# A change to a kernel

A Trainium2 kernel in raw Bass. Each change is traced through the code before it is run; then its result is given, and at the end why.

## The inputs

The reference program's inputs, by name, type and shape:

~~~text
L0_attn_query: float32 [16, 1024, 512]
L0_attn_key_param: float32 [1, 32, 512]
L0_attn_Wq: float32 [512, 512]
L0_attn_bq: float32 [512]
L0_attn_Wk: float32 [512, 512]
L0_attn_bk: float32 [512]
L0_attn_Wv: float32 [512, 512]
L0_attn_bv: float32 [512]
L0_attn_Wo: float32 [512, 512]
L0_attn_bo: float32 [512]
L0_ffn_Win: float32 [512, 64]
L0_ffn_bin_: float32 [64]
L0_ffn_W1: float32 [64, 16]
L0_ffn_b1: float32 [64, 16]
L0_ffn_W2: float32 [64, 16]
L0_ffn_b2: float32 [64]
L0_ffn_Wout: float32 [64, 512]
L0_ffn_bout: float32 [512]
~~~

## The kernel

This version passes the check below. Parts that the changes do not touch are left out, as marked.

~~~python
from contextlib import ExitStack
import concourse.bass as bass
from concourse import mybir
F32 = mybir.dt.float32
F32R = mybir.dt.float32r
BF16 = mybir.dt.bfloat16
I32 = mybir.dt.int32
ALU = mybir.AluOpType
ACT = mybir.ActivationFunctionType
AX = mybir.AxisListType
P = 128
GROUP = 4
UNROLL = 16
LOWEST = -3.0e38
EPS = 1e-5
# ... lines 16 to 24 left out
LAG_WO = 23
LAG_NORM1 = 24
LAG_Y = 25
LAG_YT = 26
LAG_S = 27
LAG_HINGE = 30
LAG_SPLIT = 34
LAG_OUT = 34
LAG_NORM2 = 35
LAG_FINAL = 36
FILL = 3
def build_kernel(nc, query, key_param, Wq, bq, Wk, bk, Wv, bv, Wo, bo,
                 Win, bin_, W1, b1, W2, b2, Wout, bout, out):
    B, L, D = query.shape
    S = key_param.shape[1]
    M, INNER = W1.shape
    HD = Wq.shape[1]
    E = 32
    H = HD // E
    C = D // P
    TILES = B * L // P
    KH = M * INNER // P
    HPC = P // S
# ... lines 48 to 50 left out
    HALF = L // H
# ... lines 52 to 55 left out
    with ExitStack() as ctx:
        def sb(name, shape, dt=F32):
            return ctx.enter_context(nc.sbuf_tensor(name, shape, dt))
        def sem(name):
            return ctx.enter_context(nc.semaphore(name))
        XR, YR, OR, UR, HR = 4, 16, 4, 8, 2
# ... lines 62 to 70 left out
        u_flat = u_sb[:].rearrange("p a h g s -> p (a h g s)")
        above = sb("above", [P, D])
        side = sb("side", [P, D], BF16)
        unread = sb("unread", [P, D], BF16)
# ... lines 75 to 87 left out
        sum1 = sb("sum1", [P, 2])
        minus_mean1 = sb("minus_mean1", [P, 2])
        shift_sq1 = sb("shift_sq1", [P, 2])
        var1 = sb("var1", [P, 2])
        ve1 = sb("ve1", [P, 1])
        rstd1 = sb("rstd1", [P, 2])
        shift1 = sb("shift1", [P, 2])
        y_sb = sb("y_sb", [P, YR, D])
        yT = sb("yT", [P, C, P])
        s_sb = sb("s_sb", [P, 2, GROUP * P])
        hinge = sb("hinge", [P, HR, GROUP * P])
        acc = sb("acc", [P, GROUP * P])
        both = sb("both", [P, GROUP * P])
        split = sb("split", [P, GROUP * P], F32R)
        sum2 = sb("sum2", [P, 2])
        minus_mean2 = sb("minus_mean2", [P, 2])
        shift_sq2 = sb("shift_sq2", [P, 2])
        var2 = sb("var2", [P, 2])
        ve2 = sb("ve2", [P, 1])
        rstd2 = sb("rstd2", [P, 2])
        shift2 = sb("shift2", [P, 2])
        o_sb = sb("o_sb", [P, OR, D])
        A_hi = sb("A_hi", [P, C, D], F32R)
        A_lo = sb("A_lo", [P, C, D], F32R)
# ... lines 112 to 118 left out
        Win_sb = sb("Win_sb", [P, C, P])
        Wout_hi = sb("Wout_hi", [P, D], F32R)
        Wout_lo = sb("Wout_lo", [P, D], F32R)
        second = sb("second", [P, GROUP * P], F32R)
        bin_sb = sb("bin_sb", [P, 1])
        w1c = sb("w1c", [P, KH])
        b1c = sb("b1c", [P, KH])
        w2c = sb("w2c", [P, KH])
        b2c = sb("b2c", [P, 1])
        ident = sb("ident", [P, P])
        go_on = sb("go_on", [P, H, TOP])
        rank_inv = sb("rank_inv", [P, S])
        minus_half = sb("minus_half", [P, 1])
        eps = sb("eps", [P, 1])
        per_row = sb("per_row", [P, 1])
# ... lines 134 to 140 stand in the diff
            hinge[0:S, 0, :], hinge[0:1, 1, :], s_sb[0:1, 1, :])
        Wout_sb = s_sb[:, 0, :]
        bout_row = o_sb[0:1, 2, :]
        rounded = split[0:1, :]
# ... lines 145 to 150 left out
        xT_ps, z_ps, uT_ps, o_ps, ys_ps, f_ps = (
            banks[0], [banks[1], banks[2]], banks[3], [banks[4], banks[5]], banks[6], banks[7])
# ... lines 153 to 155 left out
        s_xT, s_xhi, s_xlo = sem("s_xT"), sem("s_xhi"), sem("s_xlo")
        s_score, s_top, s_cum, s_cand, s_tau = sem("s_score"), sem("s_top"), sem("s_cum"), sem("s_cand"), sem("s_tau")
        s_u1, s_above, s_side, s_sums, s_sumc, s_twice, s_inv, s_step = (
            sem("s_u1"), sem("s_above"), sem("s_side"), sem("s_sums"), sem("s_sumc"), sem("s_twice"),
            sem("s_inv"), sem("s_step"))
# ... lines 161 to 163 left out
        s_u, s_uT, s_p, s_o = sem("s_u"), sem("s_uT"), sem("s_p"), sem("s_o")
# ... lines 165 to 168 left out
        s_xr = [sem(f"s_xr{i}") for i in range(YR)]
        s_r1, s_mean1, s_var1, s_ve1, s_rstd1, s_shift1 = (
            sem("s_r1"), sem("s_mean1"), sem("s_var1"), sem("s_ve1"), sem("s_rstd1"), sem("s_shift1"))
        s_y, s_yT, s_yTc, s_s = sem("s_y"), sem("s_yT"), sem("s_yTc"), sem("s_s")
        s_sc = sem("s_sc")
        s_hinge, s_acc = sem("s_hinge"), sem("s_acc")
        s_high, s_ones = sem("s_high"), sem("s_ones")
# ... lines 176 to 220 stand in the diff
        def pair_place(turn, i):
            return (turn + i // UNROLL) % 2 * (H * C * P)
        def turns_of(turn, j, lag, ring):
            return turn * (UNROLL // ring) + (j - lag) // ring
# ... lines 225 to 241 left out
        def group_of(turn, i):
            return turn * (UNROLL // GROUP) + i // GROUP
# ... lines 244 to 247 left out
        def _(sp):
# ... lines 249 to 280 left out
            def slot(turn, j):
# ... lines 282 to 309 left out
                if in_range(turn, j, LAG_XB):
# ... lines 311 to 314 left out
                    halves = [x_rows[turn + i // H, i % H, half] for half in range(2)]
                    if not isinstance(turn, int) or base + i >= YR:
                        sp.wait_ge(s_final, base + i - YR + 1)
                    for half in range(2):
                        sp.dma_start(y_sb[half * HALF:(half + 1) * HALF, i % YR, :], halves[half]).then_inc(
                            s_xr[i % YR], 16)
# ... lines 321 to 331 stand in the diff
        def _(pool):
            nc.gpsimd.memset(b2c[:], 0.0).then_inc(s_zero, 1)
            nc.gpsimd.memset(ident[:], 0.0).then_inc(s_const, 1)
# ... lines 335 to 359 left out
            def mean(t0, par, s_rows, total, s_mean, minus_mean, shift_sq, s_shift):
                if not isinstance(t0, int) or t0 >= 3:
                    pool.wait_ge(s_shift, t0 - 2)
                pool.wait_ge(s_rows, t0)
                nc.gpsimd.tensor_tensor(shift_sq[:, par:par + 1], total[:, par:par + 1], per_row_sq[:],
                                        ALU.mult).then_inc(s_mean, 1)
                nc.gpsimd.tensor_tensor(minus_mean[:, par:par + 1], total[:, par:par + 1], per_row[:],
                                        ALU.mult).then_inc(s_mean, 1)
            def norm(t0, par, s_var, var, s_ve, ve, s_mean, minus_mean, s_rstd, rstd, s_shift, shift, s_used):
                if not isinstance(t0, int) or t0 >= 2:
                    pool.wait_ge(s_rstd, t0 - 1)
                pool.wait_ge(s_var, t0)
                nc.gpsimd.tensor_tensor(ve[:], var[:, par:par + 1], eps[:], ALU.add).then_inc(s_ve, 1)
                if not isinstance(t0, int) or t0 >= 3:
                    pool.wait_ge(s_used, t0 - 2)
                    pool.wait_ge(s_shift, t0 - 2)
                pool.wait_ge(s_ve, t0)
                nc.gpsimd.tensor_tensor(rstd[:, par:par + 1], ve[:], minus_half[:], ALU.pow).then_inc(s_rstd, 1)
                pool.wait_ge(s_mean, 2 * t0)
                pool.wait_ge(s_rstd, t0)
                nc.gpsimd.tensor_tensor(shift[:, par:par + 1], minus_mean[:, par:par + 1], rstd[:, par:par + 1],
                                        ALU.mult).then_inc(s_shift, 1)
# ... lines 382 to 386 left out
            def slot(turn, j):
                base = turn * UNROLL
                if in_range(turn, j, LAG_Y):
                    i = j - LAG_Y
                    norm(base + i + 1, i % 2, s_var1, var1, s_ve1, ve1, s_mean1, minus_mean1, s_rstd1, rstd1,
                         s_shift1, shift1, s_y)
                if in_range(turn, j, LAG_FINAL):
                    i = j - LAG_FINAL
                    norm(base + i + 1, i % 2, s_var2, var2, s_ve2, ve2, s_mean2, minus_mean2, s_rstd2, rstd2,
# ... lines 396 to 404 stand in the diff
                    nc.gpsimd.tensor_tensor(split[M:P, :], both[0:M, :], split[0:M, :].bitcast(F32),
                                            ALU.subtract).then_inc(s_lo, 1)
                    pool.wait_ge(s_lo, lead // GROUP + 1)
                if in_range(turn, j, LAG_NORM1):
                    i = j - LAG_NORM1
                    mean(base + i + 1, i % 2, s_r1, sum1, s_mean1, minus_mean1, shift_sq1, s_shift1)
                if in_range(turn, j, LAG_NORM2):
                    i = j - LAG_NORM2
                    mean(base + i + 1, i % 2, s_r2, sum2, s_mean2, minus_mean2, shift_sq2, s_shift2)
                if in_range(turn, j, LAG_STEP) and pool_steps(turn, j):
                    i = j - LAG_STEP
                    pool.wait_ge(s_step, base + i + 1)
                    if not isinstance(base, int) or base + i >= UR:
                        pool.wait_ge(s_uT, base + (i - i % GROUP) - UR + GROUP)
                    nc.gpsimd.tensor_tensor(u_of(i), by_head(u_raw[:, i % 2, :]), spread(step[:]),
                                            ALU.subtract).then_inc(s_u, 1)
                if in_range(turn, j, LAG_SIDE):
                    i = j - LAG_SIDE
# ... lines 423 to 428 stand in the diff
            return banks[4] if n == len(STEPS) - 1 else banks[n % 8]
        def done(name):
            return max(i for i, (n, _) in enumerate(STEPS) if n == name) + 1
        @block.tensor
        def _(pe):
            pe.wait_ge(s_wkeys, 16 * KEY_LOADS)
            pe.wait_ge(s_const, CONSTS)
            for n, (name, c) in enumerate(STEPS):
# ... lines 437 to 458 left out
                else:
                    if c == 0:
                        pe.wait_ge(s_sev, done("WqT"))
                    for k in range(C):
                        mm = nc.tensor.matmul(ps[:, k * P:(k + 1) * P], WqT[:, k, here], K_blk[:, k, :],
                                              start=True, stop=True)
                mm.then_inc(s_smm, 1)
            def three_pass(ps, hi, lo, w_hi, w_lo, start):
                for c in range(C):
                    nc.tensor.matmul(ps[:], hi[:, c, :], w_hi[:, c, :], start=start and c == 0, stop=False)
# ... lines 469 to 474 stand in the diff
                    if b == 0:
                        pe.wait_ge(s_checked, group_of(turn, lead) + 1)
                    if not isinstance(turn, int) or base + lead + b >= 1:
                        pe.wait_ge(s_p, base + lead + b)
                    for a in range(HPC):
                        mm = nc.tensor.transpose(
# ... lines 481 to 483 left out
            def slot(turn, j):
# ... lines 485 to 504 left out
                if in_range(turn, j, LAG_X):
                    i = j - LAG_X
                    pe.wait_ge(s_x[i % XR], 16 * (turns_of(turn, j, LAG_X, XR) + 1))
                    if not isinstance(turn, int) or base + i >= 1:
                        pe.wait_ge(s_xhi, base + i)
                        pe.wait_ge(s_xlo, base + i)
                    for c in range(C):
                        mm = nc.tensor.transpose(xT_ps[:, c * P:(c + 1) * P], x_sb[:, i % XR, c * P:(c + 1) * P],
# ... lines 513 to 528 stand in the diff
                    if i % UNROLL == 0:
                        pe.wait_ge(s_p, base + i + UNROLL)
                    if isinstance(turn, int) and base + i == 0:
                        pe.wait_ge(s_Gev, PIECES)
                    pe.wait_ge(s_G[i % GR], 16 * (turns_of(turn, j, LAG_WO, GR) + 1))
                    if not isinstance(turn, int) or base + i >= 2:
                        pe.wait_ge(s_r1, base + i - 1)
                    for c in range(C):
                        mm = nc.tensor.matmul(o_ps[i % 2][:],
                                              pT[:, bass.ds(pair_place(turn, i) + (i % H * C + c) * P, P)],
# ... lines 539 to 575 stand in the diff
                    for d in range(2 * j - 2, 2 * j):
                        nc.tensor.matmul(G_ps[1][:], keysT4[:, d, :], Wv_sb[:, d, :], start=(d == 0), stop=False)
# ... lines 578 to 587 left out
                for k in pieces(turn, j):
# ... lines 589 to 594 left out
                    if with_bo:
                        nc.tensor.matmul(G_ps[a][:], ones_row, bo_row[:], start=True, stop=False)
# ... lines 597 to 602 stand in the diff
                ps = step_bank(n)
                act.wait_ge(s_smm, n + 1)
                if name == "kpT":
                    nc.scalar.copy(kpT[:, c, :], ps[:, 0:S]).then_inc(s_sev, 1)
# ... lines 607 to 627 left out
            def square(turn, j, lag, s_mean, s_before, n_before, shift_sq, s_ve, var, s_var):
                i = j - lag
                t0 = turn * UNROLL + i + 1
                act.wait_ge(s_mean, 2 * t0)
                if not isinstance(t0, int) or t0 >= 3:
                    act.wait_ge(s_ve, t0 - 2)
                if not isinstance(n_before, int) or n_before > 0:
                    act.wait_ge(s_before, n_before)
# ... lines 636 to 641 stand in the diff
                    if k == 0:
                        act.wait_ge(s_sc, lead + GROUP)
                    if lead > 0 or k >= HR:
                        act.wait_ge(s_acc, g * KH + k - HR + 1)
                    nc.scalar.activation(hinge[:, k % HR, :], s_sb[:, g % 2, :], ACT.Relu,
                                         bias=b1c[:, k:k + 1], scale=w1c[:, k:k + 1]).then_inc(s_hinge, 1)
# ... lines 648 to 661 stand in the diff
                    if lead > 0:
                        act.wait_ge(s_lo, lead // GROUP)
                        act.wait_ge(s_high, lead // GROUP)
                    nc.scalar.copy(both[0:M, :], acc[M:P, :]).then_inc(s_upper, 1)
                if in_range(turn, j, LAG_COUNT):
# ... lines 667 to 672 left out
                    for s_var, lag in ((s_var1, LAG_NORM1), (s_var2, LAG_NORM2)):
                        squares = so_far(turn, j - 1, lag)
                        if not isinstance(turn, int) or squares > 0:
# ... lines 676 to 682 stand in the diff
                        act.wait_ge(s_store[i % OR], 32 * turns_of(turn, j, LAG_FINAL, OR))
# ... lines 684 to 690 stand in the diff
                                         bias=shift1[:, i % 2:i % 2 + 1], scale=rstd1[:, i % 2:i % 2 + 1]
                                         ).then_inc(s_y, 1)
# ... lines 693 to 702 stand in the diff
                    i = j - LAG_X
                    act.wait_ge(s_xT, base + i + 1)
# ... lines 705 to 716 stand in the diff
                    act.wait_ge(s_u1, base + i + 1)
                    if not isinstance(turn, int) or base + i >= 1:
# ... lines 719 to 739 left out
                if turn == 0 and j == 4:
                    act.wait_ge(s_vT, 2)
                    nc.scalar.copy(VT_rep, G_ps[0][:]).then_inc(s_vTc, 1)
                for k in pieces(turn, j):
                    act.wait_ge(s_Gmm, k + 1)
                    if k % HPC == 0 and k >= HPC * STAGES:
# ... lines 746 to 751 stand in the diff
            for c in range(C):
# ... lines 753 to 795 left out
            def residual(t1, ps, s_prod, other, s_other, n_other, rows, total, s_mean, s_rows):
                dve.wait_ge(s_prod, t1)
                dve.wait_ge(s_other, n_other)
                if not isinstance(t1, int) or t1 >= 3:
# ... lines 800 to 805 stand in the diff
                base = turn * UNROLL
# ... lines 807 to 824 left out
                if in_range(turn, j, LAG_NORM1):
                    i = j - LAG_NORM1
                    residual(base + i + 1, o_ps[i % 2], s_o, y_sb[:, i % YR, :], s_xr[i % YR],
                             32 * (turns_of(turn, j, LAG_NORM1, YR) + 1), y_sb[:, i % YR, :],
                             sum1[:, i % 2:i % 2 + 1], s_mean1, s_r1)
                if in_range(turn, j, LAG_STEP):
# ... lines 831 to 865 stand in the diff
                    dve.wait_ge(s_inv, base + i + 1)
# ... lines 867 to 941 left out
            def hinge_step(turn, j, half):
                for lead, k in hinges(turn, j, half):
                    g = lead // GROUP
                    dve.wait_ge(s_hinge, g * KH + k + 1)
                    if k == 0:
                        if lead > 0:
                            dve.wait_ge(s_both, g)
                        nc.vector.tensor_scalar(acc[:], hinge[:, k % HR, :], w2c[:, k:k + 1], b2c[:],
                                                ALU.mult, ALU.add).then_inc(s_acc, 1)
                    else:
                        dve.wait_ge(s_acc, g * KH + k)
# ... lines 953 to 958 stand in the diff
_OUTS = [((16, 1024, 512), 'float32')]
# ... lines 960 to 977 left out
~~~

## The check

Each version is built for the chip and then run in the instruction-level simulator with its race detector on. The run must end, and the outputs must be finite and agree with the reference within bounds. A version can fail by a data race, a semaphore race, a deadlock, NaN or inf, wrong values, a read of memory that it has not written, or a refusal by the build. The simulator fills memory that was never written with NaN and refuses most reads of bytes that still belong to an earlier tile.

## Change 1, to the kernel above

~~~diff
--- before.py
+++ after.py
@@ -134,7 +134,13 @@
         per_row_sq = sb("per_row_sq", [P, 1])
         rest, ranked = u_raw[:, 1, :].rearrange("p (h s) -> p h s", h=H), sb("ranked", [P, H, S // TOP, TOP])
         ones_s = sb("ones_s", [P, S])
-        last_split, last_second = A_hi[:, 0, :], A_lo[:, 0, :]
+        end_split = [(A_hi[:, n, :], A_lo[:, n, :]) for n in range(2)]
+        END = 12
+        sum_end, minus_mean_end, shift_sq_end, var_end, ve_end, rstd_end, shift_end = (
+            sb(name, [P, END]) for name in (
+                "sum_end", "minus_mean_end", "shift_sq_end", "var_end", "ve_end", "rstd_end", "shift_end"))
+        both_halves = sb("both_halves", [P, M])
+        w2_rows = u_flat[:, 0:KH * M].rearrange("p (k m) -> p k m", k=KH)
         Wk_sb, Wv_sb, Wq_sb, Wo_sb = (y_sb[:, n * C:(n + 1) * C, :] for n in range(4))
         WqT = u_flat[:, 0:C * D].rearrange("p (c n) -> p c n", c=C)
         kp_sb, c_full, bv_row = (
@@ -176,45 +182,72 @@
         s_upper, s_both, s_hi, s_lo = sem("s_upper"), sem("s_both"), sem("s_hi"), sem("s_lo")
         s_f, s_r2, s_mean2, s_var2 = sem("s_f"), sem("s_r2"), sem("s_mean2"), sem("s_var2")
         s_foldc, s_folds = sem("s_foldc"), sem("s_folds")
+        s_halves, s_w2rows, s_kmm, s_hisum = sem("s_halves"), sem("s_w2rows"), sem("s_kmm"), sem("s_hisum")
+        s_mean_end, s_sq_v, s_sq_a = sem("s_mean_end"), sem("s_sq_v"), sem("s_sq_a")
+        s_ve_end, s_rstd_end, s_shift_end = sem("s_ve_end"), sem("s_rstd_end"), sem("s_shift_end")
+        s_final_p, s_final_v, s_final_a = sem("s_final_p"), sem("s_final_v"), sem("s_final_a")
         s_ve2, s_rstd2, s_shift2, s_final = sem("s_ve2"), sem("s_rstd2"), sem("s_shift2"), sem("s_final")
         s_const, s_wload, s_smm, s_sev, s_ready = (
             sem("s_const"), sem("s_wload"), sem("s_smm"), sem("s_sev"), sem("s_ready"))
         s_wkeys, s_wq = sem("s_wkeys"), sem("s_wq")
         s_zero, s_blk, s_c = sem("s_zero"), sem("s_blk"), sem("s_c")
         block = ctx.enter_context(nc.Block())
-        SLOTS = TILES + FILL * UNROLL
-        def slots(eng, slot):
-            for turn in range(SLOTS // UNROLL):
-                for j in range(UNROLL):
-                    slot(turn, j)
+        SLOTS = TILES + LAG_WO
+        def slots(eng, slot, count=SLOTS):
+            for n in range(count):
+                slot(n // UNROLL, n % UNROLL)
         def in_range(turn, j, lag):
             return not isinstance(turn, int) or 0 <= turn * UNROLL + j - lag < TILES
         def pool_steps(turn, j):
             return isinstance(turn, int) and turn * UNROLL + j < LAG_WO
-        def vector_finishes(turn):
-            return isinstance(turn, int) and turn >= TILES // UNROLL
+        def vector_finishes(turn, j):
+            return turn * UNROLL + j >= TILES + FILL
         LAST = TILES - GROUP
+        ENDING = (LAST - GROUP, LAST)
+        FIRST_END = SLOTS - LAG_NORM2
+        ON_VECTOR = LAST - 6 * GROUP
         ALONE_S = TILES - LAG_YT
         ALONE_F = TILES + UNROLL - LAG_OUT
         def s_place(i):
             return xT_ps if i >= ALONE_S else ys_ps
         def f_place(i):
+            if i >= LAST - 2 * GROUP:
+                return (f_ps, uT_ps, o_ps[0], o_ps[1])[i % GROUP]
             return uT_ps if i >= ALONE_F and i % 2 else f_ps
+        FINAL_P = list(range(FIRST_END - 1, FIRST_END + 6))
+        FINAL_V = [FIRST_END + 6, FIRST_END + 8, FIRST_END + 10]
+        FINAL_A = [FIRST_END + 7, FIRST_END + 9, FIRST_END + 11]
+        SQUARE_V = list(range(FIRST_END, FIRST_END + 6))
+        SQUARE_A = list(range(FIRST_END + 6, TILES))
+        def end_col(i):
+            return slice(i - FIRST_END, i - FIRST_END + 1)
+        def pair_cols(n):
+            return slice(2 * n, 2 * n + 2)
+        def final_end(eng, i, s_done):
+            if i >= FIRST_END:
+                eng.wait_ge(s_shift_end, (i - FIRST_END) // 2 + 1)
+                scale, shift = rstd_end[:, end_col(i)], shift_end[:, end_col(i)]
+            else:
+                eng.wait_ge(s_shift2, i + 1)
+                scale, shift = rstd2[:, i % 2:i % 2 + 1], shift2[:, i % 2:i % 2 + 1]
+            row = y_sb[:, i % YR, :]
+            if eng is nc.scalar:
+                op = nc.scalar.activation(row, row, ACT.Identity, bias=shift, scale=scale)
+            else:
+                op = eng.tensor_scalar(row, row, scale, shift, ALU.mult, ALU.add)
+            op.then_inc(s_done, 1)
+        SUMS = ENDING[0] // GROUP * KH
+        def end_sums(g):
+            return z_ps[g][0:M, :]
         def hinges(turn, j, half):
             n = turn * UNROLL + j - LAG_HINGE
             lead, q = n - n % GROUP, n % GROUP
-            if 0 <= lead < LAST:
-                return [(lead, 2 * q + half)]
-            if lead == LAST and 2 * q < GROUP:
-                return [(lead, 4 * q + 2 * half), (lead, 4 * q + 2 * half + 1)]
-            return []
+            return [(lead, 2 * q + half)] if 0 <= lead < ENDING[0] else []
         def split_lead(turn, j):
             n = turn * UNROLL + j - LAG_SPLIT
-            if n == LAST - 2:
-                return LAST
-            return n if 0 <= n < LAST and n % GROUP == 0 else None
+            return n if 0 <= n < ENDING[0] and n % GROUP == 0 else None
         def split_of(lead):
-            return (last_split, last_second) if lead == LAST else (split[:], second[:])
+            return end_split[ENDING.index(lead)] if lead in ENDING else (split[:], second[:])
         def so_far(turn, j, lag):
             n = turn * UNROLL + j - lag + 1
             return min(max(n, 0), TILES) if isinstance(n, int) else n
@@ -321,11 +354,18 @@
                 if in_range(turn, j, LAG_STORE):
                     i = j - LAG_STORE
                     halves = [out_rows[turn + i // H, i % H, half] for half in range(2)]
-                    sp.wait_ge(s_final, base + i + 1)
+                    place = o_sb[:, i % OR, :]
+                    if base + i >= FIRST_END - 1:
+                        place = y_sb[:, i % YR, :]
+                        for s_done, tiles in ((s_final_p, FINAL_P), (s_final_v, FINAL_V), (s_final_a, FINAL_A)):
+                            if base + i in tiles:
+                                sp.wait_ge(s_done, tiles.index(base + i) + 1)
+                    else:
+                        sp.wait_ge(s_final, base + i + 1)
                     for half in (1, 0):
-                        sp.dma_start(halves[half], o_sb[half * HALF:(half + 1) * HALF, i % OR, :]).then_inc(
+                        sp.dma_start(halves[half], place[half * HALF:(half + 1) * HALF, :]).then_inc(
                                          s_store[i % OR], 16)
-            slots(sp, slot)
+            slots(sp, slot, TILES + LAG_STORE)
             for r in range(OR):
                 sp.wait_ge(s_store[r], 32 * (TILES // OR))
         @block.gpsimd
@@ -396,9 +436,16 @@
                          s_shift2, shift2, s_final)
                 if base + j == TILES + LAG_SCORE:
                     pool.wait_ge(s_score, TILES)
-                    nc.gpsimd.memset(last_second.bitcast(F32), 1.0).then_inc(s_ones, 1)
+                    for _, high in end_split:
+                        nc.gpsimd.memset(high.bitcast(F32), 1.0).then_inc(s_ones, 1)
+                if base + j == TILES + UNROLL:
+                    nc.gpsimd.tensor_tensor(both_halves[:], ident[:, 0:M], ident[:, M:P], ALU.add).then_inc(s_halves, 1)
+                    pool.wait_ge(s_halves, 1)
+                    pool.wait_ge(s_p, TILES)
+                    nc.gpsimd.tensor_tensor(w2_rows, both_halves[:].unsqueeze(1).broadcast_to([P, KH, M]),
+                                            w2c[:].unsqueeze(2).broadcast_to([P, KH, M]), ALU.mult).then_inc(s_w2rows, 1)
                 lead = split_lead(turn, j)
-                if lead is not None and lead != LAST:
+                if lead is not None and lead < ON_VECTOR:
                     pool.wait_ge(s_upper, lead // GROUP + 1)
                     nc.gpsimd.tensor_tensor(both[0:M, :], acc[0:M, :], both[0:M, :], ALU.add).then_inc(s_both, 1)
                     pool.wait_ge(s_hi, lead // GROUP + 1)
@@ -423,6 +470,56 @@
                     fold(s_side, base + i + 1, side, s_foldc)
                     fold(s_above, base + i + 1, above, s_folds)
             slots(pool, slot)
+            def norm1(i):
+                norm(i + 1, i % 2, s_var1, var1, s_ve1, ve1, s_mean1, minus_mean1, s_rstd1, rstd1, s_shift1, shift1, s_y)
+            def mean_pair(n):
+                cols = pair_cols(n)
+                pool.wait_ge(s_r2, FIRST_END + 2 * n + 2)
+                nc.gpsimd.tensor_tensor(shift_sq_end[:, cols], sum_end[:, cols], per_row_sq[:].broadcast_to([P, 2]),
+                                        ALU.mult).then_inc(s_mean_end, 1)
+                nc.gpsimd.tensor_tensor(minus_mean_end[:, cols], sum_end[:, cols], per_row[:].broadcast_to([P, 2]),
+                                        ALU.mult).then_inc(s_mean_end, 1)
+            def norm_pair(n):
+                cols = pair_cols(n)
+                if 2 * n + FIRST_END in SQUARE_V:
+                    pool.wait_ge(s_sq_v, 2 * n + 2)
+                    nc.gpsimd.tensor_scalar(ve_end[:, cols], var_end[:, cols], 1.0 / D, EPS, ALU.mult,
+                                            ALU.add).then_inc(s_ve_end, 1)
+                else:
+                    pool.wait_ge(s_sq_a, 2 * n + 2 - len(SQUARE_V))
+                    nc.gpsimd.tensor_tensor(ve_end[:, cols], var_end[:, cols], eps[:].broadcast_to([P, 2]),
+                                            ALU.add).then_inc(s_ve_end, 1)
+                pool.wait_ge(s_ve_end, n + 1)
+                nc.gpsimd.tensor_tensor(rstd_end[:, cols], ve_end[:, cols], minus_half[:].broadcast_to([P, 2]),
+                                        ALU.pow).then_inc(s_rstd_end, 1)
+                pool.wait_ge(s_mean_end, 2 * n + 2)
+                pool.wait_ge(s_rstd_end, n + 1)
+                nc.gpsimd.tensor_tensor(shift_end[:, cols], minus_mean_end[:, cols], rstd_end[:, cols],
+                                        ALU.mult).then_inc(s_shift_end, 1)
+            norm1(TILES - 2)
+            mean(TILES, (TILES - 1) % 2, s_r1, sum1, s_mean1, minus_mean1, shift_sq1, s_shift1)
+            i = FIRST_END - 1
+            norm(i + 1, i % 2, s_var2, var2, s_ve2, ve2, s_mean2, minus_mean2, s_rstd2, rstd2, s_shift2, shift2, s_final)
+            norm1(TILES - 1)
+            final_end(nc.gpsimd, FINAL_P[0], s_final_p)
+            mean_pair(0)
+            mean_pair(1)
+            norm_pair(0)
+            for i in FINAL_P[1:3]:
+                final_end(nc.gpsimd, i, s_final_p)
+            norm_pair(1)
+            for i in FINAL_P[3:5]:
+                final_end(nc.gpsimd, i, s_final_p)
+            mean_pair(2)
+            mean_pair(3)
+            norm_pair(2)
+            for i in FINAL_P[5:7]:
+                final_end(nc.gpsimd, i, s_final_p)
+            norm_pair(3)
+            mean_pair(4)
+            mean_pair(5)
+            norm_pair(4)
+            norm_pair(5)
         STEPS = ([("kpT", c) for c in range(C)] + [("keysT", c) for c in range(C)]
                  + [("WqT", c) for c in range(C)] + [("c", 0)] + [("A", c) for c in range(C)])
         def step_bank(n):
@@ -469,6 +566,53 @@
                     nc.tensor.matmul(ps[:], hi[:, c, :], w_lo[:, c, :], start=False, stop=False)
                     mm = nc.tensor.matmul(ps[:], lo[:, c, :], w_hi[:, c, :], start=False, stop=(c == C - 1))
                 return mm
+            def units_t(turn, j):
+                base = turn * UNROLL
+                i = j - LAG_YT
+                pe.wait_ge(s_y, base + i + 1)
+                if base + i >= 1:
+                    pe.wait_ge(s_yTc, base + i)
+                    if s_place(base + i - 1) is ys_ps:
+                        pe.wait_ge(s_sc, base + i)
+                for c in range(C):
+                    mm = nc.tensor.transpose(ys_ps[:, c * P:(c + 1) * P], y_sb[:, i % YR, c * P:(c + 1) * P],
+                                             ident[:])
+                mm.then_inc(s_yT, 1)
+            def units(turn, j):
+                base = turn * UNROLL
+                i = j - LAG_YT
+                pe.wait_ge(s_yTc, base + i + 1)
+                s_ps = s_place(base + i)
+                if base + i == ALONE_S:
+                    pe.wait_ge(s_xhi, TILES)
+                    pe.wait_ge(s_xlo, TILES)
+                elif base + i > ALONE_S:
+                    pe.wait_ge(s_sc, base + i)
+                for c in range(C):
+                    mm = nc.tensor.matmul(s_ps[:, 0:P], Win_sb[:, c, :], yT[:, c, :], start=(c == 0),
+                                          stop=(c == C - 1))
+                mm.then_inc(s_s, 1)
+            def feed_forward(turn, j):
+                base = turn * UNROLL
+                i = j - LAG_OUT
+                if i % GROUP == 0:
+                    pe.wait_ge(s_lo, group_of(turn, i) + 1)
+                    pe.wait_ge(s_high, group_of(turn, i) + 1)
+                    if isinstance(turn, int) and base + i == 0:
+                        pe.wait_ge(s_ready, C + 2)
+                        pe.wait_ge(s_c, 5)
+                if LAST - 2 * GROUP + 2 <= base + i < ENDING[0]:
+                    pe.wait_ge(s_r1, TILES - GROUP + i % GROUP + 1)
+                elif base + i >= ENDING[0]:
+                    pe.wait_ge(s_r2, base + i - 3)
+                elif base + i >= 1:
+                    pe.wait_ge(s_r2, base + i - 1 if base + i > ALONE_F else base + i)
+                if base + i == ALONE_F + 1:
+                    pe.wait_ge(s_p, TILES)
+                here = slice(i % GROUP * P, (i % GROUP + 1) * P)
+                f, (parts, high) = f_place(base + i), split_of(base + i - i % GROUP)
+                nc.tensor.matmul(f[:], parts[:, here], Wout_hi[:], start=True, stop=False)
+                nc.tensor.matmul(f[:], high[:, here], Wout_lo[:], start=False, stop=True).then_inc(s_f, 1)
             def probabilities(turn, j, half):
                 for lead, b in batches(turn, j, half):
                     base = turn * UNROLL
@@ -513,16 +657,7 @@
                                                  ident[:])
                     mm.then_inc(s_xT, 1)
                 if in_range(turn, j, LAG_YT):
-                    i = j - LAG_YT
-                    pe.wait_ge(s_y, base + i + 1)
-                    if base + i >= 1:
-                        pe.wait_ge(s_yTc, base + i)
-                        if s_place(base + i - 1) is ys_ps:
-                            pe.wait_ge(s_sc, base + i)
-                    for c in range(C):
-                        mm = nc.tensor.transpose(ys_ps[:, c * P:(c + 1) * P], y_sb[:, i % YR, c * P:(c + 1) * P],
-                                                 ident[:])
-                    mm.then_inc(s_yT, 1)
+                    units_t(turn, j)
                 probabilities(turn, j, 0)
                 if in_range(turn, j, LAG_WO):
                     i = j - LAG_WO
@@ -539,37 +674,10 @@
                                               G_sb[:, i % GR, c, :], start=(c == 0), stop=(c == C - 1))
                     mm.then_inc(s_o, 1)
                 if in_range(turn, j, LAG_YT):
-                    i = j - LAG_YT
-                    pe.wait_ge(s_yTc, base + i + 1)
-                    s_ps = s_place(base + i)
-                    if base + i == ALONE_S:
-                        pe.wait_ge(s_xhi, TILES)
-                        pe.wait_ge(s_xlo, TILES)
-                    elif base + i > ALONE_S:
-                        pe.wait_ge(s_sc, base + i)
-                    for c in range(C):
-                        mm = nc.tensor.matmul(s_ps[:, 0:P], Win_sb[:, c, :], yT[:, c, :], start=(c == 0),
-                                              stop=(c == C - 1))
-                    mm.then_inc(s_s, 1)
+                    units(turn, j)
                 probabilities(turn, j, 1)
                 if in_range(turn, j, LAG_OUT):
-                    i = j - LAG_OUT
-                    if i % GROUP == 0:
-                        pe.wait_ge(s_lo, group_of(turn, i) + 1)
-                        pe.wait_ge(s_high, group_of(turn, i) + 1)
-                        if isinstance(turn, int) and base + i == 0:
-                            pe.wait_ge(s_ready, C + 2)
-                            pe.wait_ge(s_c, 5)
-                    if not isinstance(turn, int) or base + i >= 1:
-                        pe.wait_ge(s_r2, base + i - 1 if base + i > ALONE_F else base + i)
-                    if base + i == ALONE_F + 1:
-                        pe.wait_ge(s_p, TILES)
-                    here = slice(i % GROUP * P, (i % GROUP + 1) * P)
-                    f, (parts, high) = f_place(base + i), split_of(base + i - i % GROUP)
-                    if base + i == LAST:
-                        pe.wait_ge(s_ones, 1)
-                    nc.tensor.matmul(f[:], parts[:, here], Wout_hi[:], start=True, stop=False)
-                    nc.tensor.matmul(f[:], high[:, here], Wout_lo[:], start=False, stop=True).then_inc(s_f, 1)
+                    feed_forward(turn, j)
                 if turn == 0 and j in (1, 2):
                     if j == 1:
                         pe.wait_ge(s_wload, 16 * WLOADS)
@@ -597,6 +705,44 @@
                     nc.tensor.matmul(G_ps[a][:], VT_rep[rows, heads * P:(heads + 1) * P], Wo_sb[rows, c, :],
                                      start=not with_bo, stop=True).then_inc(s_Gmm, 1)
             slots(pe, slot)
+            def unit_sum(g, k):
+                pe.wait_ge(s_hinge, SUMS + g * KH + k + 1)
+                nc.tensor.matmul(end_sums(g), w2_rows[:, k, :], hinge[:, k % HR, :], start=(k == 1),
+                                 stop=(k == KH - 1)).then_inc(s_kmm, 1)
+            def add_acc(g):
+                pe.wait_ge(s_acc, SUMS + (g + 1) * KH // 2)
+                nc.tensor.matmul(end_sums(g), both_halves[:], acc[:], start=False, stop=False)
+            def at(i, lag):
+                return 0, i + lag
+            end = FIRST_END
+            units_t(*at(TILES - 3, LAG_YT))
+            feed_forward(*at(end + 1, LAG_OUT))
+            units(*at(TILES - 3, LAG_YT))
+            units_t(*at(TILES - 2, LAG_YT))
+            pe.wait_ge(s_u1, TILES)
+            pe.wait_ge(s_halves, 1)
+            pe.wait_ge(s_w2rows, 1)
+            unit_sum(0, 1)
+            units(*at(TILES - 2, LAG_YT))
+            feed_forward(*at(end + 2, LAG_OUT))
+            unit_sum(0, 3)
+            units_t(*at(TILES - 1, LAG_YT))
+            feed_forward(*at(end + 3, LAG_OUT))
+            unit_sum(0, 5)
+            units(*at(TILES - 1, LAG_YT))
+            add_acc(0)
+            unit_sum(0, 7)
+            unit_sum(1, 1)
+            feed_forward(*at(end + 4, LAG_OUT))
+            feed_forward(*at(end + 5, LAG_OUT))
+            unit_sum(1, 3)
+            feed_forward(*at(end + 6, LAG_OUT))
+            unit_sum(1, 5)
+            feed_forward(*at(end + 7, LAG_OUT))
+            add_acc(1)
+            unit_sum(1, 7)
+            for i in range(LAST, TILES):
+                feed_forward(*at(i, LAG_OUT))
         @block.scalar
         def _(act):
             for n, (name, c) in enumerate(STEPS):
@@ -636,6 +782,17 @@
                 nc.scalar.activation(unread[:], y_sb[:, i % YR, :], ACT.Square,
                                      bias=shift_sq[:, i % 2:i % 2 + 1], scale=1.0 / D ** 0.5,
                                      accum_out=var[:, i % 2:i % 2 + 1]).then_inc(s_var, 1)
+            def copy_s(i):
+                act.wait_ge(s_s, i + 1)
+                if i >= 2 * GROUP:
+                    act.wait_ge(s_hinge, (i // GROUP - 1) * KH)
+                nc.scalar.activation(s_sb[:, i // GROUP % 2, i % GROUP * P:(i % GROUP + 1) * P], s_place(i)[:, 0:P],
+                                     ACT.Identity, bias=bin_sb[:]).then_inc(s_sc, 1)
+            def copy_yT(i):
+                act.wait_ge(s_yT, i + 1)
+                if i >= 1:
+                    act.wait_ge(s_s, i)
+                nc.scalar.copy(yT[:].rearrange("p c n -> p (c n)"), ys_ps[:]).then_inc(s_yTc, 1)
             def make_hinge(turn, j, half):
                 for lead, k in hinges(turn, j, half):
                     g = lead // GROUP
@@ -648,14 +805,7 @@
             def slot(turn, j):
                 base = turn * UNROLL
                 if in_range(turn, j, LAG_S):
-                    i = j - LAG_S
-                    par, q = (i // GROUP) % 2, i % GROUP
-                    act.wait_ge(s_s, base + i + 1)
-                    if not isinstance(turn, int) or base + i >= 2 * GROUP:
-                        act.wait_ge(s_hinge, (group_of(turn, i) - 1) * KH)
-                    s_ps = s_place(base + i)
-                    nc.scalar.activation(s_sb[:, par, q * P:(q + 1) * P], s_ps[:, 0:P], ACT.Identity,
-                                         bias=bin_sb[:]).then_inc(s_sc, 1)
+                    copy_s(base + j - LAG_S)
                 lead = split_lead(turn, j)
                 if lead is not None:
                     act.wait_ge(s_acc, (lead // GROUP + 1) * KH)
@@ -676,7 +826,7 @@
                             act.wait_ge(s_var, squares)
                     nc.scalar.activation(by_head(unread[:]), u_of(i), ACT.Sign,
                                          accum_out=count2[:, i % UR:i % UR + 1]).then_inc(s_count2, 1)
-                if in_range(turn, j, LAG_FINAL) and not vector_finishes(turn):
+                if in_range(turn, j, LAG_FINAL) and not vector_finishes(turn, j):
                     i = j - LAG_FINAL
                     act.wait_ge(s_shift2, base + i + 1)
                     if not isinstance(turn, int) or base + i >= OR:
@@ -684,7 +834,7 @@
                     nc.scalar.activation(o_sb[:, i % OR, :], y_sb[:, i % YR, :], ACT.Identity,
                                          bias=shift2[:, i % 2:i % 2 + 1], scale=rstd2[:, i % 2:i % 2 + 1]
                                          ).then_inc(s_final, 1)
-                if in_range(turn, j, LAG_Y) and not vector_finishes(turn):
+                if in_range(turn, j, LAG_Y) and not vector_finishes(turn, j):
                     i = j - LAG_Y
                     act.wait_ge(s_shift1, base + i + 1)
                     nc.scalar.activation(y_sb[:, i % YR, :], y_sb[:, i % YR, :], ACT.Identity,
@@ -693,10 +843,8 @@
                 lead = split_lead(turn, j)
                 if lead is not None:
                     act.wait_ge(s_both, lead // GROUP + 1)
-                    if 0 < lead < LAST:
+                    if lead > 0:
                         act.wait_ge(s_f, lead)
-                    if lead == LAST:
-                        act.wait_ge(s_ones, 1)
                     nc.scalar.copy(split_of(lead)[0][0:M, :], both[0:M, :]).then_inc(s_hi, 1)
                     nc.scalar.copy(split_of(lead)[1][0:M, :], both[0:M, :]).then_inc(s_high, 1)
                 if in_range(turn, j, LAG_X):
@@ -705,12 +853,8 @@
                     if not isinstance(turn, int) or base + i >= 1:
                         act.wait_ge(s_score, base + i)
                     nc.scalar.copy(xT_hi[:].rearrange("p c n -> p (c n)"), xT_ps[:]).then_inc(s_xhi, 1)
-                if in_range(turn, j, LAG_YT) and not vector_finishes(turn):
-                    i = j - LAG_YT
-                    act.wait_ge(s_yT, base + i + 1)
-                    if not isinstance(turn, int) or base + i >= 1:
-                        act.wait_ge(s_s, base + i)
-                    nc.scalar.copy(yT[:].rearrange("p c n -> p (c n)"), ys_ps[:]).then_inc(s_yTc, 1)
+                if in_range(turn, j, LAG_YT):
+                    copy_yT(base + j - LAG_YT)
                 probabilities(turn, j, 0)
                 if in_range(turn, j, LAG_SIDE):
                     i = j - LAG_SIDE
@@ -746,6 +890,60 @@
                         act.wait_ge(s_Gst[k // HPC % STAGES], 16 * HPC * (k // HPC // STAGES))
                     nc.scalar.copy(y_sb[:, k % (HPC * STAGES), :], G_ps[k % HPC][:]).then_inc(s_Gev, 1)
             slots(act, slot)
+            def end_hinge(g, k):
+                n = g * KH + k
+                if k == 0:
+                    act.wait_ge(s_sc, ENDING[g] + GROUP)
+                if k % HR == 0:
+                    act.wait_ge(s_acc, SUMS + n // HR if n >= HR else SUMS - 1)
+                elif n >= HR:
+                    act.wait_ge(s_kmm, n // HR)
+                else:
+                    act.wait_ge(s_acc, SUMS)
+                nc.scalar.activation(hinge[:, k % HR, :], s_sb[:, ENDING[g] // GROUP % 2, :], ACT.Relu,
+                                     bias=b1c[:, k:k + 1], scale=w1c[:, k:k + 1]).then_inc(s_hinge, 1)
+            def round_sum(g):
+                parts, high = end_split[g]
+                act.wait_ge(s_kmm, (g + 1) * KH // 2)
+                act.wait_ge(s_ones, 2)
+                nc.scalar.copy(parts[0:M, :], end_sums(g)).then_inc(s_hi, 1)
+                act.wait_ge(s_hi, ENDING[g] // GROUP + 1)
+                nc.scalar.copy(high[0:M, :], parts[0:M, :].bitcast(F32)).then_inc(s_high, 1)
+            def square_end(i):
+                n = i - SQUARE_A[0]
+                act.wait_ge(s_mean_end, 2 * ((i - FIRST_END) // 2 + 1))
+                if n > 0:
+                    act.wait_ge(s_sq_a, n)
+                else:
+                    act.wait_ge(s_var1, TILES)
+                nc.scalar.activation(unread[:], y_sb[:, i % YR, :], ACT.Square, bias=shift_sq_end[:, end_col(i)],
+                                     scale=1.0 / D ** 0.5, accum_out=var_end[:, end_col(i)]).then_inc(s_sq_a, 1)
+            copy_s(LAST)
+            end_hinge(0, 0)
+            copy_yT(TILES - 3)
+            end_hinge(0, 1)
+            end_hinge(0, 2)
+            square(0, TILES - 1 + LAG_NORM1, LAG_NORM1, s_mean1, s_var2, FIRST_END, shift_sq1, s_ve1, var1, s_var1)
+            copy_s(LAST + 1)
+            end_hinge(0, 3)
+            copy_yT(TILES - 2)
+            end_hinge(0, 4)
+            copy_s(LAST + 2)
+            end_hinge(0, 5)
+            copy_yT(TILES - 1)
+            end_hinge(0, 6)
+            copy_s(LAST + 3)
+            end_hinge(0, 7)
+            end_hinge(1, 0)
+            end_hinge(1, 1)
+            round_sum(0)
+            for k in range(2, KH):
+                end_hinge(1, k)
+            round_sum(1)
+            for i in SQUARE_A:
+                square_end(i)
+            for i in FINAL_A:
+                final_end(act, i, s_final_a)
         @block.vector
         def _(dve):
             dve.wait_ge(s_const, CONSTS)
@@ -800,6 +998,11 @@
                     dve.wait_ge(s_mean, 2 * t1 - 4)
                 nc.vector.scalar_tensor_tensor(rows, ps[:], 0.0, other, ALU.add, ALU.add,
                                                accum_out=total).then_inc(s_rows, 1)
+            def make_y(i):
+                dve.wait_ge(s_y, i)
+                dve.wait_ge(s_shift1, i + 1)
+                nc.vector.tensor_scalar(y_sb[:, i % YR, :], y_sb[:, i % YR, :], rstd1[:, i % 2:i % 2 + 1],
+                                        shift1[:, i % 2:i % 2 + 1], ALU.mult, ALU.add).then_inc(s_y, 1)
             def lower_half(row):
                 return by_head(row[:])[:, :, 0:S // 2]
             def slot(turn, j):
@@ -831,35 +1034,27 @@
                     t1 = base + (j - LAG_STEP) + 1
                     dve.wait_ge(s_twice, t1)
                     nc.vector.reciprocal(twice_inv[:], twice[:]).then_inc(s_inv, 1)
-                if split_lead(turn, j) == LAST:
-                    dve.wait_ge(s_upper, TILES // GROUP)
+                late = split_lead(turn, j)
+                if late is not None and late >= ON_VECTOR:
+                    dve.wait_ge(s_upper, late // GROUP + 1)
                     nc.vector.tensor_tensor(both[0:M, :], acc[0:M, :], both[0:M, :], ALU.add).then_inc(s_both, 1)
-                    dve.wait_ge(s_hi, TILES // GROUP)
-                    nc.vector.tensor_tensor(last_split[M:P, :], both[0:M, :], last_split[0:M, :].bitcast(F32),
-                                            ALU.subtract).then_inc(s_lo, 1)
-                if in_range(turn, j, LAG_YT) and vector_finishes(turn):
-                    i = j - LAG_YT
-                    dve.wait_ge(s_yT, base + i + 1)
-                    dve.wait_ge(s_s, base + i)
-                    dve.wait_ge(s_yTc, base + i)
-                    nc.vector.tensor_copy(yT[:].rearrange("p c n -> p (c n)"), ys_ps[:]).then_inc(s_yTc, 1)
                 if in_range(turn, j, LAG_NORM2):
                     i = j - LAG_NORM2
                     residual(base + i + 1, f_place(base + i), s_f, y_sb[:, i % YR, :], s_yT, base + i + 1,
                              y_sb[:, i % YR, :], sum2[:, i % 2:i % 2 + 1], s_mean2, s_r2)
-                if in_range(turn, j, LAG_FINAL) and vector_finishes(turn):
+                if in_range(turn, j, LAG_FINAL) and vector_finishes(turn, j):
                     i = j - LAG_FINAL
                     dve.wait_ge(s_final, base + i)
                     dve.wait_ge(s_shift2, base + i + 1)
                     dve.wait_ge(s_store[i % OR], 32 * turns_of(turn, j, LAG_FINAL, OR))
                     nc.vector.tensor_scalar(o_sb[:, i % OR, :], y_sb[:, i % YR, :], rstd2[:, i % 2:i % 2 + 1],
                                             shift2[:, i % 2:i % 2 + 1], ALU.mult, ALU.add).then_inc(s_final, 1)
-                if in_range(turn, j, LAG_Y) and vector_finishes(turn):
-                    i = j - LAG_Y
-                    dve.wait_ge(s_y, base + i)
-                    dve.wait_ge(s_shift1, base + i + 1)
-                    nc.vector.tensor_scalar(y_sb[:, i % YR, :], y_sb[:, i % YR, :], rstd1[:, i % 2:i % 2 + 1],
-                                            shift1[:, i % 2:i % 2 + 1], ALU.mult, ALU.add).then_inc(s_y, 1)
+                if late is not None and late >= ON_VECTOR:
+                    dve.wait_ge(s_hi, late // GROUP + 1)
+                    nc.vector.tensor_tensor(split[M:P, :], both[0:M, :], split[0:M, :].bitcast(F32),
+                                            ALU.subtract).then_inc(s_lo, 1)
+                if in_range(turn, j, LAG_Y) and vector_finishes(turn, j):
+                    make_y(base + j - LAG_Y)
                 if in_range(turn, j, LAG_STEP):
                     i = j - LAG_STEP
                     dve.wait_ge(s_sums, base + i + 1)
@@ -953,6 +1148,70 @@
                         nc.vector.scalar_tensor_tensor(acc[:], hinge[:, k % HR, :], w2c[:, k:k + 1],
                                                        acc[:], ALU.mult, ALU.add).then_inc(s_acc, 1)
             slots(dve, slot)
+            def residual_end(i):
+                dve.wait_ge(s_f, i + 1)
+                dve.wait_ge(s_yT, i + 1)
+                nc.vector.scalar_tensor_tensor(y_sb[:, i % YR, :], f_place(i)[:], 0.0, y_sb[:, i % YR, :], ALU.add,
+                                               ALU.add, accum_out=sum_end[:, end_col(i)]).then_inc(s_r2, 1)
+            def square_end(i):
+                n = i - FIRST_END
+                dve.wait_ge(s_mean_end, 2 * (n // 2 + 1))
+                if n > 0:
+                    dve.wait_ge(s_sq_v, n)
+                nc.vector.scalar_tensor_tensor(side[:], y_sb[:, i % YR, :], minus_mean_end[:, end_col(i)],
+                                               y_sb[:, i % YR, :], ALU.add, ALU.mult,
+                                               accum_out=var_end[:, end_col(i)]).then_inc(s_sq_v, 1)
+            def add_hinge(g, k):
+                dve.wait_ge(s_hinge, SUMS + g * KH + k + 1)
+                if k == 0:
+                    if g == 0:
+                        dve.wait_ge(s_both, ENDING[0] // GROUP)
+                    else:
+                        dve.wait_ge(s_kmm, KH // 2)
+                    nc.vector.tensor_scalar(acc[:], hinge[:, 0, :], w2c[:, k:k + 1], b2c[:],
+                                            ALU.mult, ALU.add).then_inc(s_acc, 1)
+                else:
+                    dve.wait_ge(s_acc, SUMS + (g * KH + k) // 2)
+                    nc.vector.scalar_tensor_tensor(acc[:], hinge[:, 0, :], w2c[:, k:k + 1],
+                                                   acc[:], ALU.mult, ALU.add).then_inc(s_acc, 1)
+            def rest_of_sum(g):
+                parts = end_split[g][0]
+                dve.wait_ge(s_hi, ENDING[g] // GROUP + 1)
+                nc.vector.tensor_tensor(parts[M:P, :], end_sums(g), parts[0:M, :].bitcast(F32),
+                                        ALU.subtract).then_inc(s_lo, 1)
+            end, last = FIRST_END, TILES - 1
+            residual_end(end)
+            make_y(last - 1)
+            residual(last + 1, o_ps[last % 2], s_o, y_sb[:, last % YR, :], s_xr[last % YR], 32 * (TILES // YR),
+                     y_sb[:, last % YR, :], sum1[:, last % 2:last % 2 + 1], s_mean1, s_r1)
+            add_hinge(0, 0)
+            residual_end(end + 1)
+            add_hinge(0, 2)
+            make_y(last)
+            add_hinge(0, 4)
+            residual_end(end + 2)
+            add_hinge(0, 6)
+            residual_end(end + 3)
+            rest_of_sum(0)
+            add_hinge(1, 0)
+            square_end(end)
+            square_end(end + 1)
+            add_hinge(1, 2)
+            square_end(end + 2)
+            square_end(end + 3)
+            residual_end(end + 4)
+            add_hinge(1, 4)
+            residual_end(end + 5)
+            residual_end(end + 6)
+            add_hinge(1, 6)
+            residual_end(end + 7)
+            rest_of_sum(1)
+            square_end(end + 4)
+            square_end(end + 5)
+            for i in range(LAST, TILES):
+                residual_end(i)
+            for i in FINAL_V:
+                final_end(dve, i, s_final_v)
 _INS = ['query', 'key_param', 'Wq', 'bq', 'Wk', 'bk', 'Wv', 'bv', 'Wo', 'bo']
 _FFN = ['Win', 'bin_', 'W1', 'b1', 'W2', 'b2', 'Wout', 'bout']
 _NAMES = ['L0_attn_' + n for n in _INS] + ['L0_ffn_' + n for n in _FFN]
~~~

### Trace

1. Hunks in order.
   - Names: `end_split` (A_hi/A_lo slices 0 and 1), twelve-column `*_end` statistics, `both_halves`, and `w2_rows` over `u_flat`.
   - Semaphores and constants: 13 new semaphores, `SLOTS`, `vector_finishes` by slot, `ENDING`, `f_place`, the `FINAL_*` and `SQUARE_*` lists, shorter `hinges` and `split_lead`.
   - SP: stores the last tiles from `y_sb`.
   - Pool: two ones-memsets, `w2_rows`, fewer splits, then a tail.
   - PE: bodies moved into functions, then a tail using z_ps, f_ps, uT_ps and o_ps.
   - ACT: `copy_s` and `copy_yT` become functions, then a tail.
   - DVE: takes splits from ON_VECTOR on, drops its yT copy, then a tail.

2. Numbers. TILES = 16*1024/128 = 128 and SLOTS = 151, so the last slot is 150. FIRST_END = 116, LAST = 124, ENDING = (120, 124), ON_VECTOR = 100. `ident[:, 0:M] + ident[:, M:P]` needs M = 64. `2 * q + half` covers 0..7, so KH is 8 and SUMS = 240. FINAL_P is 115..121, V is 122, 124, 126, A is 123, 125, 127. SQUARE_V is 116..121, SQUARE_A is 122..127. END = 12 covers 116..127.

3. Does every tile get each stage once? At slot 150 the loop reaches WO 127, NORM1 126, Y 125, YT 124, S 123, OUT 116, NORM2 115, FINAL 114 and split lead 116; hinges finish lead 116 at slot 149. The tails begin at residual 127, make_y 126, units_t 125, copy_s 124, feed_forward 117, residual_end 116, final 115 and ENDING[0]. The joins match.

4. Slots 131 to 150: can moving splits to DVE block? At slot 134 (lead 100), ACT raises s_upper to 26 and DVE adds into `both`. ACT then waits s_both 26 and s_f 100, the latter from PE slot 133. DVE's intervening residual(99) also needs s_f 100. Its final needs s_shift2 99, which rests on the previous slot's square. DVE then takes s_hi 26 and gives s_lo 26; PE's feed_forward(100) needs that and s_r2 100. No cycle appears. The increments of s_both and s_lo move from Pool to DVE in order, because ACT waits s_lo 25 before raising s_upper 26.

5. yT copy back on ACT: `copy_yT` waits s_yT i+1 and s_s i. That covers the removed DVE waits, since s_yTc now has a single incrementer.

6. PSUM reuse by `f_place`. Tile 116 goes to f_ps, last read for 114: s_r2 115 is waited. Tile 117 goes to uT_ps, last used by 115: s_r2 116. Tile 118 goes to o_ps[0], last holding tile 126: `TILES - GROUP + i % GROUP + 1` = 127 on s_r1. Tile 119 waits 128. Tile 120 waits s_r2 117, and so on to 127 with 124. Each wait names the previous reader of that bank.

7. z_ps for `end_sums`: PE waits s_u1 128, and in WO at tile 112 has already waited s_p 128. The z readers stand in unprinted lines; these two waits come after the last tile's probabilities. Groups 0 and 1 use different banks. `start=(k == 1)` is the first matmul in each, and `add_acc` falls between k=5 and k=7, so accumulation is right under the bank-wide clearing that the Trainium skill's PSUM page describes. ACT reads the bank in `round_sum`, and DVE reads it after s_hi, so the two do not collide.

8. Hinge ring. Even k lies in slot 0 (DVE), odd k in slot 1 (PE). n=0 waits s_acc 239, the release by old k=6. n=1 waits 240. n=2 waits 241, n=3 s_kmm 1, n=8 s_acc 244, n=9 s_kmm 4, n=15 s_kmm 7. Every value matches the reader of the preceding occupant. `add_hinge(1, 0)` overwrites acc after s_kmm 4, which follows add_acc(0) in PE order; the TensorE page says matmuls complete in program order. s_acc ends at 248, the value add_acc(1) awaits.

9. Tail liveness, in dependency order.
   - DVE residual_end(116) needs s_f 117 from slot 150. Pool norm1(126) feeds make_y(126); residual 127 feeds mean(128), then ACT's square.
   - That square comes after eh(0,2), which needs add(0,0). DVE gives it after residual 127, with no need of the square.
   - ACT copy_s(125) needs units(125), which needs copy_yT(125) and copy_s(124), both earlier on ACT. eh(0,3) needs unit_sum(0,1), whose hinge is 242.
   - copy_yT(127) needs make_y(127), from norm1(127) after the square. eh(0,5) needs s_kmm 2, behind ff(118) on s_r1 127.
   - copy_s(127) needs units(127), after unit_sum(0,5) with hinge 246, issued earlier.
   - add(0,6) gives 244, then eh(1,0), unit_sum(0,7), eh(1,1), round_sum(0). DVE rest_of_sum(0) then gives s_lo 31 for ff(120).
   - In group 1, eh(1,5) needs s_kmm 6, behind ff(120) and ff(121). ff(121) needs s_r2 118, already there. add(1,6) needs hinge 255, and eh(1,7) s_kmm 7, behind ff(122) with s_r2 119.
   - rest_of_sum(1) gives s_lo 32, then ff(124..127) run and their residuals follow. No cycle.

10. Pool tail: mean_pair(1) needs s_r2 120, before DVE's squares of 118 and 119. norm_pair(2) needs s_sq_v 6, reached after rest_of_sum(1). norm_pair(3) needs s_sq_a 2, and ACT's square 122 needs s_mean_end 8, given earlier by mean_pair(3). norm_pair(4) and (5) wait 4 and 6. This drains.

11. Values. w2_rows[p,k,m] is w2c[p,k] where p mod 64 = m, and both_halves folds acc in the same way, so the sum equals the former one. DVE's square accumulates (y−mean)·y, which is D times the variance; `1.0 / D, EPS` corrects that. ACT's already carries 1/√D in its scale, and only eps is added.

12. Reused memory. `w2_rows` waits s_p 128 at slot 144, after PE has transposed all of u. The A_lo memsets wait s_score 128; ACT waits s_ones 2 and PE gets s_high through ACT. A_hi is written by ACT after s_kmm. `side`, overwritten by DVE, was last read by DVE's own reduce into `sum_side`, after Pool's folds; DVE has waited s_sumc for it. `unread` is guarded by s_var2 116, s_var1 128 and s_sq_a.

13. In-place finals on `y_sb`: s_shift_end follows both squares of the pair, and residual_end waits s_yT before changing the row. SP waits the list matching its tile. No load reuses rows 112..127, since the last lap's XB waits need s_final 112 at most, while s_final reaches 115.

14. Operand legality. GpSimd touches only SBUF. rest_of_sum has one PSUM input, and its SBUF input starts at quadrant 0. The output at partition 64 has the same form as the former split. `eng is nc.scalar` is given `act`; whether the block passes that same object is not printed. Thirteen semaphores and well under 1 KiB per partition are added.

15. Weighing. The printed lines show no unordered access, cycle or wrong count. The riskiest new access is feed_forward(118) and (119) writing the o_ps banks, closed by the wait on s_r1 127 and 128. What stays open is the identity test in `final_end` and builder acceptance of the new Pool forms. The forecast is a pass.

Verdict before the run: it passes the check (chance of passing: 76 in 100).

### Result

The version passed the check. It also gave the right result on a Trainium2 chip.

## Why change 1 passed

A near version failed with a data race:

~~~text
PsumBankConflict: PSUM bank conflict (core 0): DVE READ(bank1) and the earlier Activation READ(bank1) both use PSUM bank 1, partitions 0-31, and nothing orders them: the earlier instruction is Activation instruction #1766 and engine DVE is only synchronized with Activation instructions through #1765.
Prior Instruction I-17637 : ACT TensorCopy out=[dt.float32r@A_lo_set:[[2048, 64], [1, 512]]] in=[dt.float32@bank1_set:[[512, 64], [1, 512]]]  update:S[s_high]++1
[cut]
~~~

From that version to this one:

~~~diff
--- before.py
+++ after.py
@@ -908,5 +908,6 @@
                 act.wait_ge(s_ones, 2)
                 nc.scalar.copy(parts[0:M, :], end_sums(g)).then_inc(s_hi, 1)
-                nc.scalar.copy(high[0:M, :], end_sums(g)).then_inc(s_high, 1)
+                act.wait_ge(s_hi, ENDING[g] // GROUP + 1)
+                nc.scalar.copy(high[0:M, :], parts[0:M, :].bitcast(F32)).then_inc(s_high, 1)
             def square_end(i):
                 n = i - SQUARE_A[0]
~~~

The easiest place to break is the sum in `end_sums(g)`, a PSUM bank read by both ACT and DVE. `rest_of_sum` waits only for `s_hi` 31 for group 0, or 32 for group 1, which is the first copy in `round_sum`. So no later ACT instruction may read that bank without an order against DVE's read. Here the second copy reads `parts[0:M, :].bitcast(F32)` from SBUF, after ACT's own wait on `s_hi`.

The near version read `end_sums(g)` again. The message names I-17637, which writes `A_lo`, reads bank1 and raises `s_high`: `high` of `end_split[0]`, with `z_ps[0]` as its source. DVE is synchronized only through #1765, likely the `s_hi` copy just before it, while #1766 may still be reading the bank. DVE's side is likely the subtract in `rest_of_sum(0)`; only its bank is named.

The rule comes from the message and from the Trainium skill's PSUM page: two engines must not use one bank and quadrant unordered, reads against reads included. That page reports `PSUM_COLLISION` and wrong data for this pairing. What the near version does on a chip is not run.

The trace in hindsight. The forecast was right. Step 7 decided it: "ACT reads the bank in `round_sum`, and DVE reads it after s_hi, so the two do not collide". It is true but short: it omits that `round_sum` has two copies and that only the SBUF source of the second makes `s_hi` enough. The same sentence would have passed the near version. Step 15 put the greatest risk in the `o_ps` banks instead.

The recounted waits hold: `s_acc` 239 to 248, `s_kmm` 1 to 7, `s_r1` 127 and 128, `s_lo` 31 and 32.

Step 7 left the `z_ps` readers to unprinted lines. The result settles the doubts left open in steps 14 and 15, the identity test in `final_end` and the new Pool forms, as far as build, simulator and chip run show.

To carry over. When two engines read one PSUM bank after a change adds a copy or a subtract, list every read of that bank on the first engine and check that the semaphore the second waits on follows the last of them that is not itself ordered after the second's read, not just the first.
